# A change to a kernel

A Trainium2 kernel in raw Bass. Each change is traced through the code before it is run; then its result is given, and at the end why.

## The reference

~~~python
import numpy as np
import jax
import jax.numpy as jnp
def _softmax(x, axis=-1):
    return jax.nn.softmax(x, axis=axis)
def _gelu(x):
    return jax.nn.gelu(x, approximate=True)
def _silu(x):
    return jax.nn.silu(x)
def _sigmoid(x):
    return jax.nn.sigmoid(x)
def _layernorm(x, axis=-1, eps=1e-05):
    m = jnp.mean(x, axis=axis, keepdims=True)
    v = jnp.var(x, axis=axis, keepdims=True)
    return (x - m) / jnp.sqrt(v + eps)
def _scatter_add(tgt, idx, src, axis=0):
    return tgt.at[idx].add(src)
def _segment_sum(src, seg, n):
    return jax.ops.segment_sum(src, seg, n)
kernel_name = 'mk_gnn_preln_d2_gnn_r8_fe1c5e'
def setup_inputs(seed: int=0):
    np.random.seed(seed)
    _w = jnp.asarray
    def _rec_inputs():
        import jax
        import jax.numpy as jnp
        _gk = jax.random.key(seed)
        x = -0.0003713 + 1 * jax.random.normal(jax.random.fold_in(_gk, 1), (6250, 128), jnp.float32)
        _s = jax.random.randint(jax.random.fold_in(_gk, 2), (100000,), 0, 6250, jnp.int32)
        _d = jax.random.randint(jax.random.fold_in(_gk, 3), (100000,), 0, 6250, jnp.int32)
        _loop = jnp.arange(6250, dtype=jnp.int32)
        src = jnp.concatenate([_s, _d, _loop])
        dst = jnp.concatenate([_d, _s, _loop])
        _o = jnp.argsort(dst, stable=True)
        src = src[_o]
        dst = dst[_o]
        edge_attr_128 = 9.41057e-06 + 1 * jax.random.normal(jax.random.fold_in(_gk, 13), (206250, 128), jnp.float32)
        return (x, src, dst, edge_attr_128)
    x, src, dst, edge_attr_128 = _rec_inputs()
    def _L0_gnn_setup():
        import jax, jax.numpy as jnp
        import numpy as np
        N_NODES = 12500
        N_EDGES = 200000
        D_IN = 128
        D_OUT = 128
        BN_EPS = 1e-05
        key = jax.random.key(seed)
        ks = jax.random.split(key, 6)
        X = jax.random.normal(ks[0], (N_NODES, D_IN), dtype=jnp.float32)
        W = jax.random.normal(ks[1], (D_OUT, D_IN), dtype=jnp.float32) * (1.0 / np.sqrt(D_IN))
        b = jax.random.normal(ks[2], (D_OUT,), dtype=jnp.float32) * 0.01
        gamma = jnp.ones((D_OUT,), dtype=jnp.float32)
        beta = jnp.zeros((D_OUT,), dtype=jnp.float32)
        src = jax.random.randint(ks[3], (N_EDGES,), 0, N_NODES, dtype=jnp.int64 if jax.config.read('jax_enable_x64') else jnp.int32)
        dst = jax.random.randint(ks[4], (N_EDGES,), 0, N_NODES, dtype=jnp.int64 if jax.config.read('jax_enable_x64') else jnp.int32)
        return {'X': X, 'W': W, 'b': b, 'gamma': gamma, 'beta': beta, 'src': src, 'dst': dst}
    _L0_gnn_all = _L0_gnn_setup()
    _L0_gnn_in = {k: v for k, v in _L0_gnn_all.items() if k in ('W', 'b', 'gamma', 'beta')}
    del _L0_gnn_all
    def _L1_gnn_setup():
        import jax, jax.numpy as jnp
        import numpy as np
        N_NODES = 12500
        N_EDGES = 200000
        N_GRAPHS = 64
        D_X = 128
        D_E = 128
        D_U = 128
        HIDDEN = 128
        OUT = 128
        IN_SIZE = D_X + D_E + D_U
        key = jax.random.key(seed)
        ks = jax.random.split(key, 10)
        x = jax.random.normal(ks[0], (N_NODES, D_X), dtype=jnp.float32)
        edge_index = jax.random.randint(ks[1], (2, N_EDGES), 0, N_NODES, dtype=jnp.int64)
        edge_attr = jax.random.normal(ks[2], (N_EDGES, D_E), dtype=jnp.float32)
        u = jax.random.normal(ks[3], (N_GRAPHS, D_U), dtype=jnp.float32)
        batch = jnp.sort(jax.random.randint(ks[4], (N_NODES,), 0, N_GRAPHS, dtype=jnp.int64))
        W1 = jax.random.normal(ks[5], (IN_SIZE, HIDDEN), dtype=jnp.float32) * (1.0 / np.sqrt(IN_SIZE))
        b1 = jnp.zeros((HIDDEN,), dtype=jnp.float32)
        W2 = jax.random.normal(ks[6], (HIDDEN, HIDDEN), dtype=jnp.float32) * (1.0 / np.sqrt(HIDDEN))
        b2 = jnp.zeros((HIDDEN,), dtype=jnp.float32)
        W3 = jax.random.normal(ks[7], (HIDDEN, OUT), dtype=jnp.float32) * (1.0 / np.sqrt(HIDDEN))
        b3 = jnp.zeros((OUT,), dtype=jnp.float32)
        return {'x': x, 'edge_index': edge_index, 'edge_attr': edge_attr, 'u': u, 'batch': batch, 'W1': W1, 'b1': b1, 'W2': W2, 'b2': b2, 'W3': W3, 'b3': b3}
    _L1_gnn_all = _L1_gnn_setup()
    _L1_gnn_in = {k: v for k, v in _L1_gnn_all.items() if k in ('u', 'W1', 'b1', 'W2', 'b2', 'W3', 'b3')}
    del _L1_gnn_all
    return {'x': x, 'src': src, 'dst': dst, 'edge_attr_128': edge_attr_128, 'L0_gnn_W': _L0_gnn_in['W'], 'L0_gnn_b': _L0_gnn_in['b'], 'L0_gnn_gamma': _L0_gnn_in['gamma'], 'L0_gnn_beta': _L0_gnn_in['beta'], 'L1_gnn_u': _L1_gnn_in['u'], 'L1_gnn_W1': _L1_gnn_in['W1'], 'L1_gnn_b1': _L1_gnn_in['b1'], 'L1_gnn_W2': _L1_gnn_in['W2'], 'L1_gnn_b2': _L1_gnn_in['b2'], 'L1_gnn_W3': _L1_gnn_in['W3'], 'L1_gnn_b3': _L1_gnn_in['b3']}
def reference(x, src, dst, edge_attr_128, L0_gnn_W, L0_gnn_b, L0_gnn_gamma, L0_gnn_beta, L1_gnn_u, L1_gnn_W1, L1_gnn_b1, L1_gnn_W2, L1_gnn_b2, L1_gnn_W3, L1_gnn_b3):
    import jax
    import jax.numpy as jnp
    def _L0_gnn_ref(X, W, b, gamma, beta, src, dst):
        import jax, jax.numpy as jnp
        import numpy as np
        N_NODES = 12500
        N_EDGES = 200000
        D_IN = 128
        D_OUT = 128
        BN_EPS = 1e-05
        H = X @ W.T + b
        mu = jnp.mean(H, axis=0)
        var = jnp.mean(jnp.square(H - mu), axis=0)
        H = (H - mu) * jax.lax.rsqrt(var + BN_EPS) * gamma + beta
        n = X.shape[0]
        ones = jnp.ones(dst.shape, dtype=H.dtype)
        deg_hat = 1.0 + jax.ops.segment_sum(ones, dst, num_segments=n)
        dinv = jax.lax.rsqrt(deg_hat)
        norm = dinv[src] * dinv[dst]
        msg = H[src] * norm[:, None]
        out = jax.ops.segment_sum(msg, dst, num_segments=n)
        out = out + H * (dinv * dinv)[:, None]
        return jax.nn.relu(out)
    def _L1_gnn_ref(x, edge_index, edge_attr, u, batch, W1, b1, W2, b2, W3, b3):
        import jax, jax.numpy as jnp
        import numpy as np
        N_NODES = 12500
        N_EDGES = 200000
        N_GRAPHS = 64
        D_X = 128
        D_E = 128
        D_U = 128
        HIDDEN = 128
        OUT = 128
        IN_SIZE = D_X + D_E + D_U
        edge_dst = edge_index[1]
        agg = jax.ops.segment_sum(edge_attr, edge_dst, num_segments=x.shape[0])
        model_in = jnp.concatenate([x, agg, u[batch]], axis=1)
        h = jax.nn.relu(model_in @ W1 + b1)
        h = jax.nn.relu(h @ W2 + b2)
        return h @ W3 + b3
    edge_index = jnp.stack([src, dst])
    batch0 = jnp.zeros((6250,), jnp.int32)
    h = jnp.maximum(_layernorm(x, axis=-1), 0.0)
    x = x + _L0_gnn_ref(h, L0_gnn_W, L0_gnn_b, L0_gnn_gamma, L0_gnn_beta, src, dst)
    h = jnp.maximum(_layernorm(x, axis=-1), 0.0)
    x = x + _L1_gnn_ref(h, edge_index, edge_attr_128, L1_gnn_u, batch0, L1_gnn_W1, L1_gnn_b1, L1_gnn_W2, L1_gnn_b2, L1_gnn_W3, L1_gnn_b3)
    return x
_drawn_inputs = setup_inputs
def setup_inputs(seed=0):
    import zlib
    import numpy as np
    out = dict(_drawn_inputs(seed))
    spreads = {'L0_gnn_gamma': (1.0, 0.6),
     'L0_gnn_beta': (0.0, 0.1),
     'L1_gnn_b1': (0.0, 0.345),
     'L1_gnn_b2': (0.0, 0.1),
     'L1_gnn_b3': (0.0, 0.1)}
    factors = {'L0_gnn_b': 8.0}
    for name, (base, spread) in spreads.items():
        noise = np.random.default_rng([zlib.crc32(name.encode()), seed]).standard_normal(out[name].shape)
        drawn = base * np.exp(spread * noise) if base else spread * noise
        out[name] = jnp.asarray(drawn.astype(out[name].dtype))
    for name, factor in factors.items():
        out[name] = (out[name] * factor).astype(out[name].dtype)
    return out
~~~

## The kernel

This version passes the check below. Parts that the changes do not touch are left out, as marked.

~~~python
import math
from contextlib import ExitStack
import concourse.bass as bass
from concourse import mybir
F32 = mybir.dt.float32
F32R = mybir.dt.float32r
BF16 = mybir.dt.bfloat16
F16 = mybir.dt.float16
I32 = mybir.dt.int32
I16 = mybir.dt.int16
ALU = mybir.AluOpType
ACT = mybir.ActivationFunctionType
AX = mybir.AxisListType
P = 128
GT = 5
GE = GT * P
CG = 4
CT = CG * GT
W = 32
WT = 6
CP = CT * WT
WC = 96
R = 3
# ... lines 24 to 27 left out
def gnn_kernel(nc, x, src, dst, edge_attr, w_gcn, b_gcn, gamma, beta, u, w1, b1, w2, b2, w3, b3, out):
    N, D = x.shape
    E = src.shape[0]
# ... lines 31 to 33 left out
    CHUNKS = -(-NB // BC)
    FB = N // P
    TAILN = N - FB * P
    S = -(-E // (R * CT * P))
    STEPS = S + 1
    GLESS = (0, 1, 15)
    GN = STEPS - len(GLESS)
    GB = S * CG
    CC = R * S
    FULL = E // GE
    AW = N + WC
    KEYS = NB * WT
    DN = 2 * STEPS
# ... lines 47 to 57 left out
    with ExitStack() as ctx:
        def sb(name, shape, dt=F32, scope=ctx):
            return scope.enter_context(nc.sbuf_tensor(name, shape, dt))
        def bank(name, shape, scope):
            return scope.enter_context(nc.psum_tensor(name, shape, F32))
        def sem(name, scope):
            return scope.enter_context(nc.semaphore(name))
        def chained(v, steps):
            count = [0]
            def link(ins):
                count[0] += 1
                ins.then_inc(steps, 1)
                v.wait_ge(steps, count[0])
            return link
        dinv = sb("dinv", [P, NB])
        acc = sb("acc", [P, 2, AW])
        rel = sb("rel", [P, R, GT, GB], I16)
        drel = sb("drel", [P, DN * CG, GT], I16)
# ... lines 76 to 81 stand in the diff
        slot_now = sb("slot_now", [P, R, S])
        dense_now = sb("dense_now", [CP, DN])
        chunk_start = sb("chunk_start", [1, STEPS, R])
# ... lines 85 to 87 left out
        iota_c = sb("iota_c", [P, WC])
        iota_w = sb("iota_w", [P, W])
# ... lines 90 to 95 left out
        def layer_norm_stats(v, link, stats, mean, var, rstd, shift, var_ready, root_ready, norm_ready, meanwhile=None):
# ... lines 97 to 103 left out
            v.scalar_tensor_tensor(out=var[:], in0=rstd[:], scalar=1.0 / P, in1=shift[:],
                                   op0=ALU.mult, op1=ALU.add).then_inc(var_ready, 1)
# ... lines 106 to 109 left out
            v.scalar_tensor_tensor(out=shift[:], in0=mean[:], scalar=-1.0, in1=rstd[:],
                                   op0=ALU.mult, op1=ALU.mult).then_inc(norm_ready, 1)
# ... lines 112 to 114 left out
        def flat(tile):
            return tile[:].rearrange("p g t -> p (g t)")
        def find_scale(v, link):
            v.scalar_tensor_tensor(out=size[:, 0:1], in0=GAMMA, scalar=-1.0, in1=GAMMA, op0=ALU.mult, op1=ALU.max)
            link(v.scalar_tensor_tensor(out=size[:, 1:2], in0=BETA, scalar=-1.0, in1=BETA, op0=ALU.mult, op1=ALU.max))
            link(v.scalar_tensor_tensor(out=size[:, 0:1], in0=size[:, 0:1], scalar=math.sqrt(N) * 1.01,
                                        in1=size[:, 1:2], op0=ALU.mult, op1=ALU.add))
            link(v.tensor_scalar(size[:, 0:1], size[:, 0:1], 1e-25, None, ALU.max))
            link(v.tensor_single_scalar(size[:, 0:1].bitcast(I32), size[:, 0:1].bitcast(I32), 0x7f800000, ALU.bitwise_and))
            link(v.tensor_scalar(size[:, 1:2], size[:, 0:1], 2.0 ** -14, None, ALU.mult))
            link(v.reciprocal(size[:, 2:3], size[:, 1:2]))
# ... lines 126 to 131 stand in the diff
        HOTS = 4
        drel_last = sb("drel_last", [P, GB, GT], I16, degree)
        iota_deg = sb("iota_deg", [P, WT, CT], I16, degree)
        iota_node = sb("iota_node", [CP, P, S], F16, degree)
        ones_col = sb("ones_col", [P, 1], BF16, degree)
        deg_node = sb("deg_node", [CP, CC], scope=degree)
        node_int = sb("node_int", [CP, 2, CC], I32, degree)
        node_low = sb("node_low", [CP, CC], F16, degree)
        node_block = sb("node_block", [CP, CC], F16, degree)
        tally = sb("tally", [CP, CC], F16, degree)
# ... lines 142 to 144 left out
        hot_ready, counted, low_made, placed_deg, deg_step = (
            sem(f"deg_{n}", degree) for n in "hot counted low_made placed step".split())
        BATCHES = CC // DB
        def make_hot(v, b):
# ... lines 149 to 154 left out
            v.tensor_tensor(hot[b % HOTS][:], offsets.unsqueeze(2).to_broadcast(whole),
                            iota_deg[:].unsqueeze(1).to_broadcast(whole), ALU.is_equal).then_inc(hot_ready, 1)
# ... lines 157 to 170 left out
        def weigh_blocks(v, r):
            whole = [CP, NB, S]
            v.tensor_tensor(block_hot[:, r], block_hot[:, r], tally[:, r * S:(r + 1) * S].unsqueeze(1)
                            .to_broadcast(whole), ALU.mult).then_inc(low_made, 1)
# ... lines 175 to 193 left out
        with ExitStack() as scope:
            raw_d, raw_s = (sb(n, [GB, R, GE], I32, scope) for n in ("raw_d", "raw_s"))
            edge_f, grow, drow = (sb(n, [GB, R, GE], scope=scope) for n in ("edge_f", "grow", "drow"))
# ... lines 197 to 207 left out
            tile_min = sb("tile_min", [GB, R, GT], scope=scope)
# ... lines 209 to 232 left out
            ps_x = bank("ps_x", [P, 512], scope)
            ps_y = bank("ps_y", [P, 512], scope)
            (eps_ok, counting, dst_in, src_in, w_in, zeroed, ident_ok, consts, pen_ok, split, lows_ok, tiles_ok, groups_ok, turned,
             turn_read, lims, chosen, by_ok, rows_t, chunks_ok, slots_t, dve_step, pool_step, var_ok, root_ok, norm_ok,
             w_turned, wg_ready, h_ready, h_turned, ht_ready, lin_ready, lin_saved, bn_ok, minus_ok) = (sem(n, scope) for n in
# ... lines 238 to 246 left out
            TURNS = 4 * R + 1
# ... lines 248 to 250 left out
            x_in = [sem(f"x_in{k}", scope) for k in range(X_PARTS + 1)]
            with nc.Block() as block:
                @block.sync
                def _(sp):
# ... lines 255 to 264 left out
                    sp.dma_start(xs[:, 0:XB, :], x_full[:, 0:XB, :]).then_inc(x_in[0], 16)
                    sp.dma_start(w_raw[:], w_gcn).then_inc(w_in, 16)
                    for k, vec in enumerate((b_gcn, gamma, beta, b1, b2)):
                        sp.dma_start(cols[:, k:k + 1], vec.rearrange("(p a) -> p a", a=1)).then_inc(w_in, 16)
                    sp.dma_start(U, u[0:1, :].rearrange("a p -> p a")).then_inc(w_in, 16)
                    sp.wait_ge(zeroed, 1)
                    sp.dma_start(xs[0:TAILN, FB, :], x[FB * P:N, :]).then_inc(x_in[X_PARTS], 16)
# ... lines 272 to 275 left out
                    sp.wait_ge(dst_in, 16 * ROW_LOADS)
                    sp.wait_ge(src_in, 16 * ROW_LOADS)
                    for k in range(X_PARTS + 1):
                        sp.wait_ge(x_in[k], 16)
                    sp.wait_ge(w_in, 16 * W_LOADS)
                @block.gpsimd
                def _(pool):
# ... lines 283 to 291 left out
                    for first, fill in ((last, NOWHERE), (last + OVER, 0.0), (last + GE, NOWHERE)):
                        ins = pool.affine_select(out=pen[:], in_=pen[:], compare_op=ALU.is_ge, fill=fill,
                                                 base=first - 1, pattern=[[-1, GE]], channel_multiplier=-GE)
# ... lines 295 to 301 stand in the diff
                                  allow_small_or_imprecise_dtypes=True).then_inc(consts, 1)
                    pool.memset(ones_row[:], 1.0).then_inc(consts, 1)
                    pool.memset(ones_col[:], 1.0).then_inc(consts, 1)
                    pool.wait_ge(chosen, 1)
                    pool.wait_ge(lims, 1)
                    for r in range(R):
                        whole = [GB, CG, W]
                        pool.tensor_tensor(by_slot[:, r], in_chunk[:].unsqueeze(2).to_broadcast(whole),
                                           lim[:, r:r + 1].unsqueeze(2).to_broadcast(whole), ALU.mult)
# ... lines 311 to 334 left out
                def _(v):
# ... lines 336 to 351 left out
                    v.tensor_reduce(tile_min[:], edge_f[:].rearrange("g r (t e) -> g r t e", t=GT), AX.X, ALU.min)
                    link(v.tensor_reduce(tile_max[:], raw_d[:].rearrange("g r (t e) -> g r t e", t=GT), AX.X, ALU.max))
                    v.tensor_reduce(lim[:, 0:R], tile_min[:], AX.X, ALU.min)
                    v.tensor_reduce(lim[:, R:2 * R], tile_max[:], AX.X, ALU.max)
                    v.tensor_reduce(minus_lim[:], tile_min[:], AX.X, ALU.min, negate=True).then_inc(minus_ok, 1)
                    link(v.tensor_tensor(tile_span[:], tile_max[:], tile_min[:], ALU.subtract))
                    v.tensor_tensor(group_span[:], lim[:, R:2 * R], lim[:, 0:R], ALU.subtract)
                    link(v.tensor_reduce(widest[:, 0:1], tile_span[:], AX.XY, ALU.max))
                    link(v.tensor_reduce(widest[:, 1:2], group_span[:], AX.X, ALU.max))
                    link(v.tensor_scalar(widest[:, 1:2], widest[:, 1:2], float(WT), None, ALU.mult))
# ... lines 362 to 372 stand in the diff
                        v.wait_ge(x_in[k], 16)
                        for b in range(k * XB, (k + 1) * XB):
# ... lines 375 to 379 left out
                    def first_hots():
                        v.wait_ge(turn_read, R)
# ... lines 382 to 390 left out
                    v.tensor_copy(chunk_start[:, 0:S, 0], by_step[:, :, 0]).then_inc(chunks_ok, 1)
                    v.tensor_reduce(span_row[:, 0:1], high_rows[:, R * GB:(R + 1) * GB], AX.X, ALU.max).then_inc(chunks_ok, 1)
                    def normalize(c):
                        if c >= HELD_H:
                            v.wait_ge(h_turned, c - HELD_H + 1)
                        for k in range(width(c)):
                            n = c * BC + k
                            ins = v.tensor_scalar(h_ring[:, c % HELD_H, k, :], xs[:, n, :], rstd[:, n:n + 1],
                                                  shift[:, n:n + 1], ALU.mult, ALU.add)
# ... lines 400 to 406 left out
                        ins = v.tensor_single_scalar(lo_row[:, k, :].bitcast(I32), raw_s[:, r, :], P - 1, ALU.bitwise_and)
                    ins.then_inc(split, 1)
# ... lines 409 to 424 stand in the diff
                    normalize(2)
                    normalize(3)
                    v.tensor_copy(chunk_start[:, 0:S, 2], by_step[:, :, 2])
                    v.tensor_copy(chunk_start[:, S, 0:1], by_step[:, GN, 1:2])
                    v.tensor_copy(chunk_start[:, S, 2:3], by_step[:, GN + 1, 1:2])
                    for k, first in enumerate(GLESS):
                        last = (GLESS + (STEPS,))[k + 1]
                        if last > first + 1:
                            v.tensor_copy(chunk_start[:, first + 1:last, 1], by_step[:, first - k:last - k - 1, 1])
# ... lines 434 to 468 left out
                    weigh_degrees(v, link, ps_y)
                    for c in range(CHUNKS - 6, CHUNKS):
# ... lines 471 to 476 stand in the diff
                def _(act):
                    def save_turn(k):
# ... lines 479 to 481 left out
                        if R <= k < 2 * R:
                            act.copy(rel[:, k - R], rows[:, 0:GT, 0:GB]).then_inc(turn_read, 1)
# ... lines 484 to 498 left out
                        ins.then_inc(turn_read, 1)
# ... lines 500 to 528 left out
                def _(pe):
                    def turn_rows(k):
                        if 2 <= k < 2 * R:
                            pe.wait_ge(turn_read, k - 1)
                        elif k > 2 * R:
                            pe.wait_ge(turn_read, k)
# ... lines 535 to 555 left out
                    for k in range(R):
                        pe.wait_ge(tiles_ok, k + 1)
# ... lines 558 to 582 left out
                    def turn_h(c):
# ... lines 584 to 586 left out
                        else:
                            pe.wait_ge(turn_read, 2 * R)
# ... lines 589 to 617 left out
        passes = nc.snap(span // (W * WT) + 1)
        chunk_passes = nc.snap(chunk_span // WC + 1)
        with ExitStack() as scope:
            ps_tally = bank("ps_tally", [P, 512], scope)
            ps_degree = bank("ps_degree", [P, 512], scope)
            with nc.If(passes > 1):
                with nc.Fori(1, passes):
                    with nc.Block() as block:
                        @block.vector
                        def _(v):
                            for s in (hot_ready, counted, low_made, placed_deg, deg_step):
                                v.sem_clear(s)
                            v.tensor_scalar(iota_deg[:], iota_deg[:], float(WT), None, ALU.add)
                            v.tensor_scalar(deg_node[:], deg_node[:], float(WT), None, ALU.add)
                    with nc.Block() as block:
                        @block.vector
                        def _(v):
                            link = chained(v, deg_step)
                            low_nodes(v, link)
                            for b in range(BATCHES):
                                make_hot(v, b)
                            for r in range(R):
                                make_low(v, r)
                                ins = make_blocks(v, r)
                            link(ins)
                            weigh_degrees(v, link, ps_tally)
                            v.wait_ge(placed_deg, R)
                            v.tensor_tensor(dinv[:], dinv[:], ps_degree[:, 0:NB], ALU.add)
                        @block.tensor
                        def _(pe):
                            for b in range(BATCHES):
                                count(pe, b, ps_tally)
# ... lines 650 to 655 stand in the diff
            scaled = sb("scaled", [P, ROWS, NC], scope=scope)
            ps_rows = [bank(f"ps_rows{k}", [P, BC, P], scope) for k in range(ROWS)]
            ps_self = [bank(f"ps_self{k}", [P, NC], scope) for k in range(2)]
            (deg_root, dinv_ok, bn_link, affine, scaled_ok, h_back, row_ready, high_ready, low_ready, self_turned,
# ... lines 660 to 666 stand in the diff
                    pool.wait_ge(affine, 1)
                    for c in range(CHUNKS):
                        n = width(c) * P
                        if c >= ROWS:
                            pool.wait_ge(h_back, c - ROWS + 1)
                        pool.tensor_scalar(scaled[:, c % ROWS, 0:n], h_t[:, c * NC:c * NC + n], bn[:, 4:5], bn[:, 6:7],
                                           ALU.mult, ALU.add).then_inc(scaled_ok, 1)
                    pool.memset(acc[:, 0, NB * P:], 0.0)
                @block.tensor
                def _(pe):
                    def turn_self(c):
                        pe.wait_ge(row_ready, c + 1)
                        if c >= 2:
                            pe.wait_ge(self_saved, c - 1)
                        for k in range(width(c)):
                            ins = pe.transpose(ps_self[c % 2][:, k * P:(k + 1) * P], row_ring[:, c % ROWS, k, :], ident[:])
                        ins.then_inc(self_turned, 1)
                    for c in range(CHUNKS):
                        pe.wait_ge(scaled_ok, c + 1)
                        if c >= ROWS:
                            pe.wait_ge(row_ready, c - ROWS + 1)
                        for k in range(width(c)):
                            ins = pe.transpose(ps_rows[c % ROWS][:, k, :], scaled[:, c % ROWS, k * P:(k + 1) * P], ident[:])
                        ins.then_inc(h_back, 1)
                        if c >= 2:
                            turn_self(c - 2)
                    turn_self(CHUNKS - 2)
                    turn_self(CHUNKS - 1)
                @block.scalar
                def _(act):
                    act.activation(dinv[:], dinv[:], ACT.Sqrt, bias=1.0).then_inc(deg_root, 1)
                    def save_self(c):
                        n = width(c) * P
                        act.wait_ge(self_turned, c + 1)
                        act.copy(h_t[:, c * NC:c * NC + n], ps_self[c % 2][:, 0:n]).then_inc(self_saved, 1)
                    for c in range(CHUNKS):
                        n = width(c)
                        act.wait_ge(row_ready, c + 1)
                        act.copy(table_sb[:, c * BC:c * BC + n, 0, :], row_ring[:, c % ROWS, 0:n, :])\
                           .then_inc(high_ready, 1)
                        if c >= 1:
                            save_self(c - 1)
                    save_self(CHUNKS - 1)
                @block.vector
                def _(v):
                    link = chained(v, bn_link)
                    v.memset(h_t[:, N:], 0.0)
                    link(v.reciprocal(bn[:, 3:4], bn[:, 2:3]))
                    link(v.tensor_tensor(bn[:, 4:5], bn[:, 3:4], GAMMA, ALU.mult))
                    link(v.tensor_tensor(bn[:, 5:6], bn[:, 0:1], bn[:, 4:5], ALU.mult))
                    v.tensor_tensor(bn[:, 6:7], BETA, bn[:, 5:6], ALU.subtract).then_inc(affine, 1)
                    v.wait_ge(deg_root, 1)
                    v.reciprocal(dinv[:], dinv[:]).then_inc(dinv_ok, 1)
                    v.wait_ge(dinv_ok, 1)
                    def low_part(c):
                        n = width(c)
                        v.wait_ge(high_ready, c + 1)
                        v.tensor_tensor(table_sb[:, c * BC:c * BC + n, 1, :], row_ring[:, c % ROWS, 0:n, :],
                                        table_sb[:, c * BC:c * BC + n, 0, :], ALU.subtract)\
                         .then_inc(low_ready, 1)
                    for c in range(CHUNKS):
                        n = width(c)
                        if c >= ROWS:
                            v.wait_ge(low_ready, c - ROWS + 1)
                            v.wait_ge(self_turned, c - ROWS + 1)
                        v.wait_ge(h_back, c + 1)
                        v.tensor_tensor(row_ring[:, c % ROWS, 0:n, :], ps_rows[c % ROWS][:, 0:n, :],
                                        dinv[:, c * BC:c * BC + n].unsqueeze(2).to_broadcast([P, n, P]), ALU.mult)\
                         .then_inc(row_ready, 1)
                        if c >= 1:
                            low_part(c - 1)
                    low_part(CHUNKS - 1)
                @block.sync
                def _(sp):
                    for c in range(CHUNKS):
                        n = width(c)
                        sp.wait_ge(low_ready, c + 1)
# ... lines 744 to 750 stand in the diff
        PAIRS = CT // 2
        LAG = 2
        SLOTS = 2 * CP
        TILES = 2 * CT
# ... lines 755 to 786 left out
        with ExitStack() as scope:
            counts_sb = [sb(f"counts_sb{k}", [P, NB, SLOTS], F16, scope) for k in range(2)]
            lo_hot = sb("lo_hot", [P, 2, 2, P, 2], BF16, scope)
            key_hot = sb("key_hot", [P, 2, 2, KEYS, 2], BF16, scope)
# ... lines 791 to 802 left out
            (pass_step, hots, built, saved, multiplied, product_saved, product_turned, product_ready, attr_hots, summed, sums_saved, place_hots,
             placed, added) = (sem(n, scope) for n in (
                "pass_step", "hots", "built", "saved", "multiplied", "product_saved", "product_turned", "product_ready", "attr_hots", "summed",
                "sums_saved", "place_hots", "placed", "added"))
            rows_used, rows_hots = sem("rows_used", scope), sem("rows_hots", scope)
            attr_in = [sem(f"attr_in{k}", scope) for k in range(2)]
# ... lines 809 to 856 stand in the diff
                            for a in range(CC):
                                r, c = chunk_of(*ATTR[a])
                                if a >= 2:
                                    sp.wait_ge(summed, a - 1)
                                first = (r * GB + c * CG) * GE
                                groups = min(CG, FULL - r * GB - c * CG)
                                held = a % 2 * CG
                                for g in range(groups, CG):
                                    sp.dma_start(attr[:, held + g, :], attr_last).then_inc(last_in, 16)
                                if groups < CG:
                                    sp.wait_ge(last_in, 16 * (CG - groups))
                                sp.dma_start(attr[:, held:held + groups, :],
                                             edge_attr[first:first + groups * GE, :]
# ... lines 870 to 875 stand in the diff
                                    if n >= GATHERS:
                                        pool.wait_ge(rows_used, n - GATHERS + 1)
                                    for g in range(CG):
                                        pool.indirect_dma_start(
                                            gathered[:, n % GATHERS, g, :], None, table,
                                            bass.IndirectOffsetOnAxis(ap=index[:, s * CG + g, t:t + 1], axis=0),
                                        ).then_inc(gather_in[n % GATHERS], 16)
                        @block.scalar
                        def _(act):
                            def save_pair(s, k):
                                n = s * 2 * PAIRS + k
                                act.wait_ge(built, 2 * n + 2)
                                if k == 0 and s >= 2:
                                    act.wait_ge(multiplied, s - 1)
                                act.copy(counts_sb[s % 2][:, :, 2 * k * WT:(2 * k + 2) * WT]
                                         .rearrange("p h (t n) -> p t h n", n=WT),
                                         ps_counts[n % 2][:, :, 0:KEYS].rearrange("p t (h n) -> p t h n", n=WT))\
                                   .then_inc(saved, 1)
                            def save_product(s):
                                act.wait_ge(multiplied, s + 1)
                                if s >= 1:
                                    act.wait_ge(product_turned, s)
                                act.copy(product_t[:], ps_product[s % 2][:, 0:SLOTS]).then_inc(product_saved, 1)
                            def save_sums(a):
                                act.wait_ge(summed, a + 1)
                                if a >= 1:
                                    act.wait_ge(placed, attr_place(a - 1) + 1)
                                act.copy(sums_sb[:, 1, :], ps_sums[:, 1, 0:P]).then_inc(sums_saved, 1)
                            def save_rows(s):
                                k = gathered_before(s)
                                act.wait_ge(rows_used, GT * (k + 1))
                                if k >= 1:
                                    before = max(t for t in range(s) if gathers(t))
                                    act.wait_ge(placed, PLACE_NO["rows", before] + 1)
                                act.copy(sums_sb[:, 0, :], ps_sums[:, 0, 0:P]).then_inc(rows_saved, 1)
# ... lines 911 to 928 left out
                        def _(v):
# ... lines 930 to 932 left out
                            def make_quad(n):
                                if n >= 2:
                                    v.wait_ge(built, QUAD * (n - 1))
# ... lines 936 to 944 left out
                                v.tensor_tensor(key_hot[:, n % 2],
# ... lines 946 to 948 left out
                                 .then_inc(hots, 1)
# ... lines 950 to 955 left out
                            def make_attr_hot(s, j):
                                if s + j >= 1:
                                    v.wait_ge(summed, ATTR_NO[s - 1 + j, 1 - j] + 1)
                                make_hot(attr_hot, *chunk_of(s, j)).then_inc(attr_hots, 1)
                            def make_rows_hot(s):
                                k = gathered_before(s)
                                if k >= 1:
                                    before = max(t for t in range(s) if gathers(t))
                                    v.wait_ge(summed, ATTR_NO[before, 2] + 1)
                                    v.wait_ge(rows_used, GT * k)
                                make_hot(half_hot, 1, k)
                                make_hot(rows_hot, 1, k).then_inc(rows_hots, 1)
                            def make_place(n, nodes):
                                if n >= 2:
                                    v.wait_ge(placed, n - 1)
                                rows = nodes.shape[0]
                                v.tensor_scalar(place_hot[0:rows, n % 2, :], iota_c[0:rows, :], nodes, None,
                                                ALU.is_equal).then_inc(place_hots, 1)
                            def take_product(s):
                                v.wait_ge(product_turned, s + 1)
                                if s >= 1:
                                    v.wait_ge(placed, PLACE_NO["dense1", s - 1] + 1)
                                v.tensor_copy(product[:], ps_product[s % 2][0:CP, 0:2 * P].rearrange("p (j f) -> p j f", j=2))\
                                 .then_inc(product_ready, 1)
# ... lines 980 to 985 left out
                            def add(what, s, r, first, last):
                                n = PLACE_NO[what, s]
                                v.wait_ge(placed, n + 1)
                                if n >= 1:
                                    v.wait_ge(added, n)
# ... lines 991 to 994 left out
                                v.tensor_tensor(win, win, new, ALU.add).then_inc(added, 1)
# ... lines 996 to 1041 left out
                        def _(pe):
                            def build(s, q, first):
                                pair = q // 2
                                if q % 2 == 0 and not (first and pair < 2):
                                    pe.wait_ge(saved, s * (2 * PAIRS) + pair - 1)
                                if q % QUAD == 0:
                                    pe.wait_ge(hots, s * (2 * QUADS) + q // QUAD + 1)
                                b, part, c = q // QUAD % 2, q % QUAD // 2, q % 2
                                pe.matmul(ps_counts[pair % 2][:, c, 0:KEYS], lo_hot[:, b, part, :, c],
                                          key_hot[:, b, part, :, c], start=True, stop=True).then_inc(built, 1)
                            def multiply(side, parts):
# ... lines 1053 to 1057 left out
                                if parts[-1] == 2 * NB - 1:
                                    ins.then_inc(multiplied, 1)
# ... lines 1060 to 1189 left out
        with ExitStack() as scope:
# ... lines 1191 to 1218 left out
            with nc.Block() as block:
                @block.sync
                def _(sp):
                    sp.dma_start(w1_sb[:], w1.rearrange("(k p) n -> p k n", p=P)).then_inc(w_in, 16)
                    sp.dma_start(w2_sb[:], w2).then_inc(w_in, 16)
                    sp.dma_start(w3_sb[:], w3).then_inc(w_in, 16)
                    for c in range(CHUNKS - 1):
                        sp.dma_start(xs[:, c * BC:(c + 1) * BC, :], x_full[:, c * BC:(c + 1) * BC, :])\
                          .then_inc(x_in[c], 16)
                    sp.wait_ge(zeroed, 1)
                    sp.dma_start(xs[0:TAILN, FB, :], x[FB * P:N, :]).then_inc(x_in[CHUNKS - 1], 16)
                    sp.dma_start(b3_rows[:], b3.rearrange("(a n) -> a n", a=1).to_broadcast([P, P]))\
                      .then_inc(b3_in, 16)
                    for c in range(CHUNKS):
                        sp.wait_ge(y_ready, c + 1)
                        rows_of = y_ring[:, c % 2, :].rearrange("p (b f) -> p b f", b=BC)
                        if c < CHUNKS - 1:
                            sp.dma_start(out_full[:, c * BC:(c + 1) * BC, :], rows_of).then_inc(y_out[c % 2], 16)
                        else:
                            sp.dma_start(out[FB * P:N, :], rows_of[0:TAILN, 0, :]).then_inc(y_out[c % 2], 16)
                    for k in range(2):
                        sp.wait_ge(y_out[k], 16 * ((CHUNKS - k + 1) // 2))
                @block.gpsimd
                def _(pool):
                    pool.memset(xs[:, FB, :], 0.0).then_inc(zeroed, 1)
                    pool.wait_ge(b3_in, 16)
                    pool.wait_ge(x1_ready, CHUNKS)
                    for c in range(CHUNKS):
                        n = width(c)
                        if c >= 2:
                            pool.wait_ge(y_ready, c - 1)
                        pool.tensor_tensor(slot(x3_ring, c).rearrange("p (b f) -> p b f", b=n),
                                           xs[:, c * BC:c * BC + n, :],
                                           b3_rows[:].unsqueeze(1).to_broadcast([P, n, P]), ALU.add)\
                            .then_inc(x3_ready, 1)
                @block.vector
                def _(v):
# ... lines 1256 to 1298 left out
                def _(act):
# ... lines 1300 to 1335 left out
                def _(pe):
# ... lines 1337 to 1409 left out
~~~

## The check

Each version is built for the chip and then run in the instruction-level simulator with its race detector on. The run must end, and the outputs must be finite and agree with the reference within bounds. A version can fail by a data race, a semaphore race, a deadlock, NaN or inf, wrong values, a read of memory that it has not written, or a refusal by the build. The simulator fills memory that was never written with NaN and refuses most reads of bytes that still belong to an earlier tile. The race detector takes semaphore waits and drains, with what follows from them, as order. Queue order serves between TensorE's matmuls and transposes, except in the row-tile case below; on another engine it does not order a compute instruction's write after an earlier compute instruction's read, whatever the distance. It also counts as data races, when nothing orders them, two engines on one PSUM bank and 32-partition quadrant, reads included; two matmuls from different row tiles of one tiling mode into one bank and quadrant; and two Pool instructions in which different Q7 cores both read or both write the same 16 partitions, the cores being counted from each operand's start partition. A wait on an engine's compute instruction covers its earlier compute instructions. Most reads of SBUF or PSUM bytes last written under another tensor's name are refused, padding included.

## Change 1, to the kernel above

~~~diff
--- before.py
+++ after.py
@@ -76,6 +76,7 @@
         src_lo = sb("src_lo", [P, DN * CT], F16)
         src_hi = sb("src_hi", [P, DN * CT], F16)
         key = sb("key", [P, DN * CT], F16)
+        within = sb("within", [P, DN * CT], F16)
         index = sb("index", [P, GB, GT], I32)
         slot_node = sb("slot_node", [P, R, S])
         dense_node = sb("dense_node", [CP, DN])
@@ -126,6 +127,17 @@
             v.tensor_tensor(GAMMA, GAMMA, size[:, 2:3], ALU.mult)
             v.tensor_tensor(BETA, BETA, size[:, 2:3], ALU.mult)
             v.tensor_scalar(unscale[:], ident[:], size[:, 1:2], None, ALU.mult)
+        def find_keys(v, link):
+            link(v.tensor_scalar(within[:], flat(drel), 0.0, None, ALU.is_ge))
+            v.tensor_tensor(key[:], flat(drel), src_hi[:], ALU.add)
+            link(v.scalar_tensor_tensor(out=within[:], in0=flat(drel), scalar=float(WT), in1=within[:],
+                                        op0=ALU.is_lt, op1=ALU.mult))
+            v.tensor_tensor(key[:], key[:], within[:], ALU.mult)
+        def begin_pass(v, link):
+            v.tensor_copy(slot_now[:], slot_node[:])
+            v.tensor_copy(dense_now[:], dense_node[:])
+            link(v.tensor_copy(starts[:], chunk_start[:]))
+            v.tensor_scalar(starts_int[:], starts[:], float(N), None, ALU.min)
         h_t = acc[:, 0, 0:NB * P]
         xs = acc[:, 1, 0:NB * P].rearrange("p (b f) -> p b f", f=P)
         degree = ExitStack()
@@ -295,7 +307,7 @@
                         link(ins)
                     pool.sem_inc(pen_ok, 1)
                     for target, pattern, base in (
-                            (iota_c, [[1, WC]], 0), (iota_w, [[1, W]], -W), (iota_deg, [[1, WT], [0, CT]], WT),
+                            (iota_c, [[1, WC]], 0), (iota_w, [[1, W]], 0), (iota_deg, [[1, WT], [0, CT]], 0),
                             (slot_row, [[0, CG], [1, W]], 0), (deg_row, [[1, WT], [0, CT]], 0),
                             (dense_row, [[0, CT], [1, WT]], 0)):
                         pool.iota(target[:], pattern, base=base, channel_multiplier=0,
@@ -362,11 +374,10 @@
                     v.scalar_tensor_tensor(out=lim[:, 6:7], in0=widest[:, 0:1], scalar=float(W), in1=widest[:, 1:2],
                                            op0=ALU.mult, op1=ALU.max).then_inc(lims, 1)
                     for k, r in enumerate(BLOCKS):
-                        v.scalar_tensor_tensor(out=drow[:, k, :].rearrange("g (t e) -> g t e", t=GT),
-                                               in0=edge_f[:, r, :].rearrange("g (t e) -> g t e", t=GT),
-                                               scalar=float(WT),
-                                               in1=tile_min[:, r, :].unsqueeze(2).to_broadcast([GB, GT, P]),
-                                               op0=ALU.add, op1=ALU.subtract).then_inc(tiles_ok, 1)
+                        v.tensor_tensor(drow[:, k, :].rearrange("g (t e) -> g t e", t=GT),
+                                        edge_f[:, r, :].rearrange("g (t e) -> g t e", t=GT),
+                                        tile_min[:, r, :].unsqueeze(2).to_broadcast([GB, GT, P]), ALU.subtract)\
+                         .then_inc(tiles_ok, 1)
                     v.wait_ge(x_in[X_PARTS], 16)
                     v.bn_stats(stats[:, FB, :], xs[:, FB, :])
                     for k in range(X_PARTS):
@@ -409,16 +420,13 @@
                     v.wait_ge(slots_t, 1)
                     v.tensor_copy(deg_node[:], ps_x[0:CP, 2 * CC:3 * CC])
                     link(v.tensor_copy(start_all[:], ps_x[:, CC:2 * CC].rearrange("p (r s) -> p r s", r=R)))
-                    v.scalar_tensor_tensor(out=slot_node[:], in0=ps_x[:, 0:CC].rearrange("p (r s) -> p r s", r=R),
-                                           scalar=-float(W), in1=start_all[:], op0=ALU.add, op1=ALU.subtract)
+                    v.tensor_tensor(slot_node[:], ps_x[:, 0:CC].rearrange("p (r s) -> p r s", r=R), start_all[:],
+                                    ALU.subtract)
                     for k, r in enumerate((0, 2)):
-                        v.scalar_tensor_tensor(out=dense_node[:, k * S:(k + 1) * S],
-                                               in0=ps_x[0:CP, 3 * CC + k * S:3 * CC + (k + 1) * S],
-                                               scalar=-float(WT), in1=start_all[0:CP, r, :],
-                                               op0=ALU.add, op1=ALU.subtract)
-                    v.scalar_tensor_tensor(out=dense_node[:, 2 * S:DN], in0=ps_x[0:CP, 3 * CC + 2 * S:3 * CC + DN],
-                                           scalar=-float(WT), in1=start_all[0:CP, 1, GN:S],
-                                           op0=ALU.add, op1=ALU.subtract)
+                        v.tensor_tensor(dense_node[:, k * S:(k + 1) * S], ps_x[0:CP, 3 * CC + k * S:3 * CC + (k + 1) * S],
+                                        start_all[0:CP, r, :], ALU.subtract)
+                    v.tensor_tensor(dense_node[:, 2 * S:DN], ps_x[0:CP, 3 * CC + 2 * S:3 * CC + DN],
+                                    start_all[0:CP, 1, GN:S], ALU.subtract)
                     low_nodes(v, link)
                     make_hot(v, 2)
                     make_hot(v, 3)
@@ -471,6 +479,9 @@
                         ins = bn_part(c)
                     link(ins)
                     v.bn_aggr(bn[:, 0:2], bstats[:].rearrange("p c k -> p (c k)")).then_inc(bn_ok, 1)
+                    v.wait_ge(turn_read, TURNS)
+                    find_keys(v, link)
+                    begin_pass(v, link)
                     v.wait_ge(placed_deg, R)
                     v.tensor_tensor(dinv[:], dinv[:], ps_x[:, 0:NB], ALU.add)
                 @block.scalar
@@ -650,6 +661,7 @@
                             place_degrees(pe, ps_degree)
         degree.close()
         table_sb = sb("table_sb", [P, NB, 2, P], F16)
+        table_out = sem("table_out", ctx)
         ROWS = 3
         with ExitStack() as scope:
             row_ring = sb("row_ring", [P, ROWS, BC, P], scope=scope)
@@ -660,7 +672,6 @@
              self_saved) = (sem(n, scope) for n in (
                 "deg_root", "dinv_ok", "bn_link", "affine", "scaled_ok", "h_back", "row_ready", "high_ready", "low_ready",
                 "self_turned", "self_saved"))
-            table_out = sem("table_out", scope)
             with nc.Block() as block:
                 @block.gpsimd
                 def _(pool):
@@ -744,7 +755,6 @@
                         sp.dma_start(table_blocks[:, c * BC:c * BC + n, :],
                                      table_sb[:, c * BC:c * BC + n, :, :].rearrange("p b a f -> p b (a f)"))\
                           .then_inc(table_out, 16)
-                    sp.wait_ge(table_out, 16 * CHUNKS)
         ATTRS = 8
         GATHERS = GT
         QUADS = CT // QUAD
@@ -809,48 +819,45 @@
             gather_in = [sem(f"gather_in{k}", scope) for k in range(GATHERS)]
             rows_saved = sem("rows_saved", scope)
             last_in = sem("last_in", scope)
-            with nc.Fori(0, passes):
-                with nc.Block() as block:
-                    @block.vector
-                    def _(v):
-                        v.sem_clear(pass_step)
-                        link = chained(v, pass_step)
-                        inside = key_hot[:].rearrange("p a b n c -> p (a b n c)")[:, 0:DN * CT]
-                        v.tensor_scalar(iota_w[:], iota_w[:], float(W), None, ALU.add)
-                        v.tensor_scalar(slot_node[:], slot_node[:], float(W), None, ALU.add)
-                        v.tensor_scalar(dense_node[:], dense_node[:], float(WT), None, ALU.add)
-                        link(v.tensor_scalar(flat(drel), flat(drel), -float(WT), None, ALU.add))
-                        v.tensor_scalar(slot_now[:], slot_node[:], float(WC), None, ALU.add)
-                        v.tensor_scalar(dense_now[:], dense_node[:], float(WC), None, ALU.add)
-                        v.tensor_scalar(starts[:], chunk_start[:], -float(WC), None, ALU.add)
-                        link(v.tensor_scalar(inside, flat(drel), 0.0, None, ALU.is_ge))
-                        v.tensor_tensor(key[:], flat(drel), src_hi[:], ALU.add)
-                        link(v.scalar_tensor_tensor(out=inside, in0=flat(drel), scalar=float(WT), in1=inside,
-                                                    op0=ALU.is_lt, op1=ALU.mult))
-                        v.tensor_tensor(key[:], key[:], inside, ALU.mult)
-                with nc.Fori(0, chunk_passes):
+            with nc.Fori(0, passes) as slot_pass:
+                with nc.If(slot_pass > 0):
                     with nc.Block() as block:
-                        @block.sync
-                        def _(sp):
-                            for s in (summed, rows_used, last_in, *attr_in):
-                                sp.sem_clear(s)
-                        @block.scalar
-                        def _(act):
-                            for s in (hots, built, saved, multiplied, product_saved, product_turned, product_ready):
-                                act.sem_clear(s)
-                        @block.gpsimd
-                        def _(pool):
-                            pool.dma_reset()
-                            for s in (attr_hots, rows_hots, sums_saved, rows_saved, place_hots, placed, added, *gather_in):
-                                pool.sem_clear(s)
                         @block.vector
                         def _(v):
                             v.sem_clear(pass_step)
                             link = chained(v, pass_step)
-                            v.tensor_scalar(slot_now[:], slot_now[:], -float(WC), None, ALU.add)
-                            v.tensor_scalar(dense_now[:], dense_now[:], -float(WC), None, ALU.add)
-                            link(v.tensor_scalar(starts[:], starts[:], float(WC), None, ALU.add))
-                            v.tensor_scalar(starts_int[:], starts[:], float(N), None, ALU.min)
+                            v.tensor_scalar(iota_w[:], iota_w[:], float(W), None, ALU.add)
+                            v.tensor_scalar(slot_node[:], slot_node[:], float(W), None, ALU.add)
+                            v.tensor_scalar(dense_node[:], dense_node[:], float(WT), None, ALU.add)
+                            link(v.tensor_scalar(flat(drel), flat(drel), -float(WT), None, ALU.add))
+                            find_keys(v, link)
+                            v.tensor_scalar(slot_now[:], slot_node[:], float(WC), None, ALU.add)
+                            v.tensor_scalar(dense_now[:], dense_node[:], float(WC), None, ALU.add)
+                            v.tensor_scalar(starts[:], chunk_start[:], -float(WC), None, ALU.add)
+                with nc.Fori(0, chunk_passes) as chunk_pass:
+                    with nc.If(slot_pass + chunk_pass + 1 > 0):
+                        with nc.Block() as block:
+                            @block.sync
+                            def _(sp):
+                                for s in (summed, rows_used, last_in, *attr_in):
+                                    sp.sem_clear(s)
+                            @block.scalar
+                            def _(act):
+                                for s in (hots, built, saved, multiplied, product_saved, product_turned, product_ready):
+                                    act.sem_clear(s)
+                            @block.gpsimd
+                            def _(pool):
+                                pool.dma_reset()
+                                for s in (attr_hots, rows_hots, sums_saved, rows_saved, place_hots, placed, added, *gather_in):
+                                    pool.sem_clear(s)
+                            @block.vector
+                            def _(v):
+                                v.sem_clear(pass_step)
+                                link = chained(v, pass_step)
+                                v.tensor_scalar(slot_now[:], slot_now[:], -float(WC), None, ALU.add)
+                                v.tensor_scalar(dense_now[:], dense_now[:], -float(WC), None, ALU.add)
+                                link(v.tensor_scalar(starts[:], starts[:], float(WC), None, ALU.add))
+                                v.tensor_scalar(starts_int[:], starts[:], float(N), None, ALU.min)
                     with nc.Block() as block:
                         @block.sync
                         def _(sp):
@@ -870,6 +877,7 @@
                                              .rearrange("(g p t) f -> p g (t f)", p=P, t=GT)).then_inc(attr_in[a % 2], 16)
                         @block.gpsimd
                         def _(pool):
+                            pool.wait_ge(table_out, 16 * CHUNKS)
                             for s in range(GN):
                                 for t in range(GT):
                                     n = s * GT + t
~~~

### Trace

**Step 1. The diff in order.**
- New `within`, F16 `[P, DN*CT]`, on the outer stack.
- New helpers: `find_keys` writes `within` and `key` from `drel` and `src_hi`. `begin_pass` writes `slot_now`, `dense_now`, `starts` and `starts_int`.
- The iota bases of `iota_w` and `iota_deg` become 0 (were -W and WT).
- `drow` loses its `+WT`.
- `slot_node` loses `-W`, and `dense_node` loses `-WT`.
- The first DVE block gains `wait_ge(turn_read, TURNS)`, `find_keys` and `begin_pass`.
- `table_out` moves to `ctx`. SP's `wait_ge(table_out, 16 * CHUNKS)` goes, and Pool gains the same wait before its gathers.
- The pass loops get `If(slot_pass > 0)` and `If(slot_pass + chunk_pass + 1 > 0)` around the preparation blocks.

**Step 2. Constants.** E = 206250, R = 3, CT = 20, P = 128. A chunk holds 2560 edges. S = ceil(206250/7680) = 27, STEPS = 28, GN = 25, DN = 56. `within` takes 56 * 20 * 2 = 2240 bytes a partition. The later scopes are partly left out, so no space total can be formed; the growth is small.

**Step 3. Do the moved bases agree with each other?** Before, the degree phase compared `drel` (+WT) with `iota_deg` from WT, so the difference was 0. Now both start at 0. A later degree pass adds WT to `iota_deg` and `deg_node`, unchanged. For slots, `iota_w` was -W and the first pass added W, giving 0; now it is 0 and the first pass is skipped. `slot_node` was offset - W, then + W; now it is the offset itself. `dense_node` and `drel` follow with WT. Entering slot pass 0 the four values equal the old ones, and pass 1 adds W or WT once, or for `drel` takes WT off once. The bases agree.

**Step 4. The new DVE code in the first block.** `find_keys` reads `drel` and `src_hi`. ScalarE writes turned rows such as `rel` in `save_turn`, each with `turn_read`; the exact lines for `drel` and `src_hi` are left out. The new `v.wait_ge(turn_read, TURNS)` asks for all 13 turns. Inside, the first `within` write is linked before its reader. The sum into `key` is unlinked, but the next `link(...)` waits on a later DVE instruction, which covers it. The product then reads settled `key` and `within`. In `begin_pass`, `link(v.tensor_copy(starts[:], chunk_start[:]))` precedes the `starts_int` read. `chunk_start` and `slot_node` were written long before, with linked instructions in between. A DVE read-after-write needs such a wait by the Trainium skill's VectorE page, and each pair has one. Operands are SBUF at partition 0, legal for VectorE.

**Step 5. The moved `table_out` wait.** SP issues CHUNKS stores of `table_sb` to the table and no longer waits. Do later readers or writers meet them? Gathers from the table are issued by Pool after `pool.wait_ge(table_out, 16 * CHUNKS)`, the full count that the skill's DMA page asks for. `table_sb` lives outside the closed scope, so `row_ring` and the other freed buffers are not sources of these stores. `table_out` on `ctx` keeps its number while stores are in flight, and no clear list names it. A second pass meets the same value and goes on. `pool.dma_reset()` now may run while SP's stores fly; these are HWDGE stores from SP, not Pool's ring. The Trainium skill does not say what this builder call covers, so no fault is rested on it.

**Step 6. The conditions, first trip.** `slot_pass = 0`: `If(slot_pass > 0)` is false, so the block with
`v.tensor_scalar(slot_now[:], slot_node[:], float(WC), None, ALU.add)` and `starts = chunk_start - WC` is skipped. That pre-bias by WC = 96 exists so that the inner block can take it off. For `slot_pass = 0`, `chunk_pass = 0`, the inner condition is 0 + 0 + 1 > 0, which is true. It is true for every nonnegative pair, so the inner block always runs.

What does it do to the values of `begin_pass`, which has no bias? `slot_now = slot_node - 96`, `dense_now = dense_node - 96`, `starts = chunk_start + 96`, `starts_int = min(chunk_start + 96, N)`. In the old code the first inner trip gave `slot_node`, `dense_node`, `chunk_start`.

**Step 7. Does anything make up for the shift?** `make_place` compares `iota_c` (0..95) with the `nodes` operand, `ALU.is_equal`. A node at offset 10 in its chunk now gives -86; one at 95 gives -1. All offsets 0..95 become negative and match no column. The placed window is zero for them, and the window itself is 96 nodes too high. Offsets 96..191 would match, at the right address.

How many passes? A chunk of 2560 edges at about 33 edges a node spans near 78 nodes, so `chunk_span // WC + 1` is likely 1. Then nothing is placed at all. With more passes, trip 1 shifts another 96 on, and the offsets 0..95 are still never taken. With `slot_pass = 1` the bias is present and trip 0 is right, but this holds only for later slots, not for those of pass 0.

**Step 8. Could something stop sooner?** The window start is clamped at N, and AW = N + WC covers it, so no access leaves `acc`. Zeros are finite. `acc[:, 0]` keeps the self term. The clears in the inner block run as they did before, on all first trips, so no semaphore keeps a stale count. Waits and increments in the main block are unchanged apart from `table_out`, whose CHUNKS stores each add 16. No hang is seen.

**Step 9. Later phases.** The GCN sum keeps only its self term, and the edge-attribute sum, 33 or so unit normals per node, is missing. Both feed the output through layers of order one, so the error is far above rounding.

**Step 10. Weighing.** The certain fault is the always-true inner `If` against the unbiased `begin_pass`. It strikes on every schedule in the first trip and leaves finite, wrong numbers. The lesser risks are `dma_reset` with table stores in flight, the 2240 added bytes, and how the builder treats a condition that is always true. The forecast is a mismatch with the reference.

Verdict before the run: it gives wrong values (chance of passing: 3 in 100).

### Result

The version gave wrong values.

~~~text
output 0 (6250, 128): relative error 7.635e-01 (under 2e-2 is asked for); farthest at (4338, 13): -0.45931267738342285 for 8.592734336853027
~~~

## Trying a fix

Steps 6 and 7 found this: the relative error 7.635e-01, with -0.459 for 8.593 at (4338, 13), fits sums missing behind the `WC` shift of trip 0. The repair must skip that preparation when `slot_pass` and `chunk_pass` are both 0, since `begin_pass` supplies unbiased values.

~~~diff
--- before.py
+++ after.py
@@ -836,5 +836,5 @@
                             v.tensor_scalar(starts[:], chunk_start[:], -float(WC), None, ALU.add)
                 with nc.Fori(0, chunk_passes) as chunk_pass:
-                    with nc.If(slot_pass + chunk_pass + 1 > 0):
+                    with nc.If(slot_pass + chunk_pass > 0):
                         with nc.Block() as block:
                             @block.sync
~~~

On the first trip the window now starts at `chunk_start`, and every later trip still prepares its values and clears its semaphores. A later slot pass has its `WC` bias taken off as before. The new risk is that the first trip relies on fresh semaphores and no `dma_reset`; nothing printed uses those semaphores earlier, though left-out lines might. Space totals stay as they were, so a pass is likely. Chance of passing: 91 in 100.

The patched version passed the check.

The run confirms that the shift on the first trip was the fault; the patched version was not run on a chip. The patch cures it in one line and gives up no part of the change. The result does not show how many passes ran, so the later trips rest on the code: there the bias and the shift still pair. No other printed place needs mending.

## Why change 1 failed

The rule that decides is the kernel's own pairing of bias and shift, in the code: the block that takes off `WC` may run only on values that carry the bias, or that an earlier trip has left in place. The previous kernel ran the block on every trip too, but the bias of the slot-pass block cancelled the first shift. The same instructions would compute the same wrong offsets on a chip.

The trace in hindsight. The forecast was right, and steps 6 and 7 decided it. Recounted: 206250 / 7680, rounded up, gives 27, and 2560 / 33 gives about 78 nodes. That one chunk pass suffices is an estimate ("is likely 1"), on which step 9's "only its self term" rests; the fault holds without it. Step 4 rested partly on left-out `save_turn` lines. The result shows that no hang or build refusal came first. Step 5's doubt, `dma_reset` while table stores may be in flight, stays open for the failing version on a chip, where it was not run. In the patched version trip 0 of slot pass 0 skips that reset, and the later resets follow Pool's wait on `table_out`.

To carry over. When a loop's first-trip preparation is hoisted out and the in-loop step put under a condition, evaluate the condition at trip 0 and follow each value up to its first use: a removed pre-bias needs the first shift to be skipped.
